# A change to a kernel

A Trainium2 kernel in raw Bass for eight cores. Each change is traced through the code before it is run; then its result is given, and at the end why.

## The inputs

From the reference program:

~~~python
kernel_name = 'mk_sandwich_d1_jaxref_1024_85deba'
def setup_inputs(seed: int = 0):
    np.random.seed(seed)
    _w = jnp.asarray
    def _L0_attn_setup():
        import jax, jax.numpy as jnp
        import numpy as np
        B, S, D = (4, 2048, 1024)
        KD, VD = (1024, 1024)
        key = jax.random.key(seed)
        ks = jax.random.split(key, 9)
        sc_in = 1.0 / np.sqrt(D)
        sc_v = 1.0 / np.sqrt(VD)
        return {'x': jax.random.normal(ks[0], (B, S, D), dtype=jnp.float32), 'Wq': jax.random.normal(ks[1], (KD, D), dtype=jnp.float32) * sc_in, 'bq': jax.random.normal(ks[2], (KD,), dtype=jnp.float32) * 0.01, 'Wk': jax.random.normal(ks[3], (KD, D), dtype=jnp.float32) * sc_in, 'bk': jax.random.normal(ks[4], (KD,), dtype=jnp.float32) * 0.01, 'Wv': jax.random.normal(ks[5], (VD, D), dtype=jnp.float32) * sc_in, 'bv': jax.random.normal(ks[6], (VD,), dtype=jnp.float32) * 0.01, 'Wo': jax.random.normal(ks[7], (D, VD), dtype=jnp.float32) * sc_v, 'bo': jax.random.normal(ks[8], (D,), dtype=jnp.float32) * 0.01}
    _L0_attn_in = _L0_attn_setup()
    def _L0_ffn_setup():
        import jax, jax.numpy as jnp
        import numpy as np
        INT4_QMAX = 7.0
        def simulate_quantize_int4(w):
            scale = jnp.max(jnp.abs(w)) / INT4_QMAX
            q = jnp.clip(jnp.round(w / scale), -8.0, 7.0)
            return q * scale
        key = jax.random.key(seed)
        k_x, k_w, k_bias, k_a, k_b = jax.random.split(key, 5)
        d_in, features, rank = (1024, 1024, 16)
        x = jax.random.normal(k_x, (4, 8192, d_in), dtype=jnp.float32)
        kernel = jax.random.normal(k_w, (d_in, features), dtype=jnp.float32)
        bias = jax.random.normal(k_bias, (features,), dtype=jnp.float32)
        a = jax.random.normal(k_a, (d_in, rank), dtype=jnp.float32) * (1.0 / np.sqrt(d_in))
        b = jax.random.normal(k_b, (rank, features), dtype=jnp.float32) * 0.01
        return {'x': x, 'kernel': kernel, 'bias': bias, 'a': a, 'b': b}
    _L0_ffn_in = _L0_ffn_setup()
    _d = {
        "L0_attn_x": _L0_attn_in["x"],
        "L0_attn_Wq": _L0_attn_in["Wq"],
        "L0_attn_bq": _L0_attn_in["bq"],
        "L0_attn_Wk": _L0_attn_in["Wk"],
        "L0_attn_bk": _L0_attn_in["bk"],
        "L0_attn_Wv": _L0_attn_in["Wv"],
        "L0_attn_bv": _L0_attn_in["bv"],
        "L0_attn_Wo": _L0_attn_in["Wo"],
        "L0_attn_bo": _L0_attn_in["bo"],
        "L0_ffn_kernel": _L0_ffn_in["kernel"],
        "L0_ffn_bias": _L0_ffn_in["bias"],
        "L0_ffn_a": _L0_ffn_in["a"],
        "L0_ffn_b": _L0_ffn_in["b"],
    }
    _x0 = _d["L0_attn_x"]
    _d["L0_attn_x"] = jax.random.normal(jax.random.fold_in(jax.random.key(seed), 1), (16, 4096, 1024), dtype=_x0.dtype)
    del _x0
    return _d
~~~

## The kernel

This version passes the check below. Parts that the changes do not touch are left out, as marked.

~~~python
import numpy as np
from contextlib import ExitStack
import concourse.bass as bass
import concourse.mybir as mybir
from concourse.bass_utils import run_bass_kernel_spmd
F32 = mybir.dt.float32
BF16 = mybir.dt.bfloat16
AF = mybir.ActivationFunctionType
ALU = mybir.AluOpType
AX = mybir.AxisListType
D = 1024
SEQ = 4096
NSEQ = 2
EPS = 1e-5
NEGBIG = -1.0e30
MAGIC = 12582912.0
AORD = [(1, g) for g in range(7, -1, -1)] + [(0, g) for g in range(7, -1, -1)]
NA = 4 * len(AORD)
def a_steps():
    out = []
    for k in range(8):
        out.append(("WL", k, 0))
# ... lines 23 to 84 left out
ASTEPS = a_steps()
JDONE = {_n: _i + 1 for _i, _n in enumerate(st[1] for st in ASTEPS if st[0] == "J")}
BORD = [(0, t) for t in (19, 31, 10, 30, 0, 29, 11, 28, 1, 27, 12, 26, 2, 25, 13, 24, 3, 23, 14, 22, 4, 21, 9, 20, 5, 18, 8, 17,
# ... lines 88 to 90 left out
FIRST = {}
# ... lines 92 to 94 left out
LAST = {_g: max(_i for _i, (_s, _t) in enumerate(BORD) if _s == 0 and _t >= 4 * _g) for _g in range(8)}
RELOAD = {}
# ... lines 97 to 99 left out
def pieces(i):
    n = BORD[i][1] + 1
    return [(0, n)] if n <= 12 else [(0, n // 2), (n // 2, n)]
NB = len(BORD)
NPC = [len(pieces(i)) for i in range(NB)]
CP = [sum(NPC[:i]) for i in range(NB + 1)]
NCH = [(t + 4) // 4 for _, t in BORD]
CS = [sum(NCH[:i]) for i in range(NB + 1)]
def slot_of(seq, g):
    return g if seq == 0 else 7 - g
def pair_ring():
    uses = [("u", 0)]
    for st in ASTEPS:
        if st[0] == "bo":
            uses.append(("bo", 0))
        elif st[0] in ("N", "V"):
            uses.append((st[0], st[1]))
    return uses
PUSE = pair_ring()
PNUM = {k: n for n, k in enumerate(PUSE)}
def build_nc():
    nc = bass.Bass("TRN2", target_bir_lowering=False, dynamic_dma_scratch_size=1024)
    x_in = nc.dram_tensor("x", [NSEQ, SEQ, D], F32, kind="ExternalInput").ap()
    w_h = {n: nc.dram_tensor(n, [D, D], F32, kind="ExternalInput").ap()
           for n in ("wv", "woT", "fk")}
    w_h.update({n: nc.dram_tensor(n, [2, 4, 128, 1024], F32, kind="ExternalInput").ap() for n in ("wq", "wk")})
    bc_h = {n: nc.dram_tensor(n, [128, 8], F32, kind="ExternalInput").ap() for n in ("bq", "bk", "bv")}
    bo_h = nc.dram_tensor("bo", [128, D], F32, kind="ExternalInput").ap()
    fbias_h = nc.dram_tensor("fbias", [1, D], F32, kind="ExternalInput").ap()
    fa_h = nc.dram_tensor("fa", [128, 128], F32, kind="ExternalInput").ap()
    fb_h = nc.dram_tensor("fb", [16, D], F32, kind="ExternalInput").ap()
    y_out = nc.dram_tensor("y", [NSEQ, SEQ, D], F32, kind="ExternalOutput").ap()
    g_scr = nc.dram_tensor("g_scr", [NSEQ, 32, 128, 1024], BF16, kind="Internal").ap()
    h_scr = nc.dram_tensor("h_scr", [8, 128, 4096], BF16, kind="Internal").ap()
    v_scr = nc.dram_tensor("v_scr", [8, 128, 4096], BF16, kind="Internal").ap()
# ... lines 135 to 139 left out
    with ExitStack() as ctx:
        ec = ctx.enter_context
        def sb(name, cols, dt, parts=128):
            return ec(nc.sbuf_tensor(name, [parts, cols], dt))
        def over(name, cols, dt):
            with nc.sbuf_tensor(name, [128, cols], dt) as t:
                pass
            return t
        with nc.sbuf_tensor("wqb", [128, 8192], BF16) as wqb, nc.sbuf_tensor("wkb", [128, 8192], BF16) as wkb:
            pass
        with nc.sbuf_tensor("wvb", [128, 8192], BF16) as wvb, nc.sbuf_tensor("hP2", [128, 4096], BF16) as hP2:
            pass
        with nc.sbuf_tensor("under_xe", [128, 16384], BF16), nc.sbuf_tensor("xe", [128, 4096], F32) as xe:
            pass
        with nc.sbuf_tensor("fbst", [128, 1024], F32) as fbst:
# ... lines 155 to 157 left out
        V = sb("V", 8 * 4096, BF16)
        woTb = over("woTb", 8192, BF16)
        W = sb("W", 8192, BF16)
        with nc.sbuf_tensor("M", [128, 8192], BF16) as M:
            with nc.sbuf_tensor("hP", [128, 4096], BF16) as hP, nc.sbuf_tensor("bkB", [128, 1024], BF16) as bkB, \
                    nc.sbuf_tensor("bvB", [128, 1024], BF16) as bvB, nc.sbuf_tensor("bqb", [128, 8], BF16) as bqb:
                pass
            with nc.sbuf_tensor("N", [128, 8192], BF16) as N, nc.sbuf_tensor("Gst", [128, 4096], BF16) as Gst, \
                    nc.sbuf_tensor("u", [128, 1024], F32) as u, nc.sbuf_tensor("h", [128, 3072], BF16) as h:
                pass
        SA = sb("SA", 4096, F32)
        P = sb("P", 4096, BF16)
        PT = sb("PT", 2 * 4096, BF16)
        h2 = sb("h2", 2 * 1024, BF16)
        h2T = sb("h2T", 2 * 1024, BF16)
        ec(nc.sbuf_tensor("gap", [128, 1024], BF16))
        a_f = over("a_f", 128, F32)
        with nc.sbuf_tensor("junk", [128, 1024], BF16) as junk, nc.sbuf_tensor("boT", [128, 1024], F32) as boT:
# ... lines 176 to 193 left out
        def ps(name, cols, dt):
            return ec(nc.psum_tensor(name, [128, cols], dt))
        def bank_of_two_kinds(name):
            with nc.psum_tensor(name, [128, 1024], BF16) as t:
                pass
            return t
# ... lines 200 to 204 left out
        O = ps("O", 1024, F32)
        with nc.psum_tensor("T2", [128, 1024], BF16) as T2, nc.psum_tensor("T3", [128, 1024], BF16) as T3:
            pass
        F = ps("F", 1024, F32)
        TP = (T0, T1, T2, T3, T0, T2, T3, T0)
        SR, PP = (S0, S1, S2), (O, F)
        MB = (S0[:], S1[:], S2[:], X0[:], O[:, 0:512], O[:, 512:1024], F[:, 0:512], F[:, 512:1024])
        def sem(name):
            return ec(nc.semaphore(name))
# ... lines 214 to 262 left out
        def sA(n, lo, hi=None):
            b = (n % 4) * 24
            return stA[:, b + lo:b + (lo + 1 if hi is None else hi)]
        def sB(i, lo, hi=None):
            b = (i % 4) * 64
            return st[:, b + lo:b + (lo + 1 if hi is None else hi)]
        def xs(i):
            return xr[:, (i % 4) * 1024:(i % 4 + 1) * 1024]
        def xa(n):
            return xe[:, (n - 4) * 1024:(n - 3) * 1024] if 4 <= n < 8 else xs(n)
        def gq(i):
            return h2[:, 0:1024] if i == 1 else Gq[:, (i % 3) * 1024:(i % 3 + 1) * 1024]
        def hs(n):
            if n < 4:
                return hP[:, n * 1024:(n + 1) * 1024]
            if n < 8:
                return hP2[:, (n - 4) * 1024:(n - 3) * 1024]
            return h[:, (n % 3) * 1024:(n % 3 + 1) * 1024]
        def part(i, j, hh):
            o = 1024 * (4 * i + 2 * j + hh)
            return wst[:, o:o + 1024]
        def m_part(c, hh):
            return M[:, c * 1024 + hh * 512:c * 1024 + (hh + 1) * 512]
        def a_slot(n):
            seq, g = AORD[n // 4]
            return g, 4 * g + n % 4
        block = ec(nc.Block())
        def tensor_prog(t):
            def merge(k, c, hh):
                mm = t.matmul(out=MB[c % 4 + 4 * hh], lhsT=wqb[:, k * 1024 + c * 128:k * 1024 + (c + 1) * 128],
                              rhs=wkb[:, k * 1024 + hh * 512:k * 1024 + (hh + 1) * 512], start=(k == 0), stop=(k == 7))
                if k == 7:
                    mm.then_inc(m_d, 1)
# ... lines 296 to 347 left out
        def tp_free(e, n):
            if n % 2:
                e.wait_ge(tp_evv, n // 2 + 1)
            else:
                e.wait_ge(tp_eva, n // 2 + 1)
# ... lines 353 to 389 left out
                elif c == 0:
                    for k in range(4):
                        t.wait_ge(hx_tr[k], 16 * (a - 1))
                for dc in range(8):
                    mm = t.matmul(out=SR[n % 3][:], lhsT=M[:, dc * 1024 + c * 128:dc * 1024 + (c + 1) * 128],
                                  rhs=hT[:, g * 4096 + dc * 512:g * 4096 + (dc + 1) * 512],
                                  start=(dc == 0), stop=(dc == 7))
                mm.then_inc(g_d, 1)
            elif kind == "bo":
                num = PNUM["bo", 0]
                pair_free(t, num)
                tp_free(t, 5)
                tp_free(t, 6)
                t.wait_ge(casto_d, 8)
                for hh in range(2):
                    for k in range(8):
                        mm = t.matmul(out=PP[num % 2][:, hh * 512:(hh + 1) * 512], lhsT=bvB[:, k * 128:(k + 1) * 128],
                                      rhs=woTb[:, k * 1024 + hh * 512:k * 1024 + (hh + 1) * 512],
                                      start=(k == 0), stop=(k == 7))
                mm.then_inc(bo_d, 1)
            elif kind == "N":
                num = PNUM["N", a]
                pair_free(t, num)
                t.wait_ge(castv_d, 8)
                for k in range(8):
                    for hh in range(2):
                        mm = t.matmul(out=PP[num % 2][:, hh * 512:(hh + 1) * 512],
                                      lhsT=wvb[:, k * 1024 + a * 128:k * 1024 + (a + 1) * 128],
                                      rhs=woTb[:, k * 1024 + hh * 512:k * 1024 + (hh + 1) * 512],
                                      start=(k == 0), stop=(k == 7))
                mm.then_inc(n_d, 1)
            elif kind == "V":
                n = a
                num = PNUM["V", n]
                g, tt = a_slot(n)
                pair_free(t, num)
                for dc in range(8):
                    if n == 0:
                        t.wait_ge(n_ev, dc + 1)
                    for hh in range(2):
                        mm = t.matmul(out=PP[num % 2][:, hh * 512:(hh + 1) * 512],
                                      lhsT=hT[:, g * 4096 + dc * 512 + (n % 4) * 128:g * 4096 + dc * 512 + (n % 4 + 1) * 128],
                                      rhs=N[:, dc * 1024 + hh * 512:dc * 1024 + (hh + 1) * 512],
                                      start=(dc == 0), stop=(dc == 7))
                mm.then_inc(v_d, 1)
            elif kind == "Q":
                if a == 0:
                    t.wait_ge(fs_d, 1)
                    t.transpose(out=X0[0:1, 0:128], in_=fq[:, 8:9], identity=identf[:]).then_inc(fq_d, 1)
                else:
                    t.wait_ge(ones_d, 1)
                    t.wait_ge(fs_d, 5)
                    t.matmul(out=X0[:, 128:130], lhsT=onesf[0:1, 0:128], rhs=fq[0:1, 12:14],
                             start=True, stop=True).then_inc(fq_d, 1)
        def ffn_bank(i, hh):
            if i in (NB - 4, NB - 1):
                return SR[hh][:]
            return (O if i == NB - 3 else F)[:, hh * 512:(hh + 1) * 512]
        def values_pair(i):
            return F if i == NB - 1 else O
        def pt_use(i, p):
            return sum(NPC[j] > p for j in range(i % 2, i, 2))
        def scores(t, i):
            seq, tile = BORD[i]
            t.wait_ge(gq_ld[i % 3], 16 * (i // 3 + 1))
            for c in range(NCH[i]):
                j = CS[i] + c
                wd = min(512, 128 * (tile + 1) - 512 * c)
                sl = slot_of(seq, c)
                if j < 3:
                    t.wait_ge(g_ev, 126 + j)
                else:
                    t.wait_ge(abs_d, j - 2)
                if seq and FIRST[seq, c] == i:
                    t.wait_ge(hl_ld[sl], 16)
                for dc in range(8):
                    mm = t.matmul(out=SR[(j + 2) % 3][:, 0:wd], lhsT=gq(i)[:, dc * 128:(dc + 1) * 128],
                                  rhs=hT[:, sl * 4096 + dc * 512:sl * 4096 + dc * 512 + wd],
                                  start=(dc == 0), stop=(dc == 7))
                mm.then_inc(s_d, 1)
        def values(t, i):
            seq, tile = BORD[i]
            if i == NB - 1:
                t.wait_ge(z_d, NB - 4)
            elif i:
                t.wait_ge(x1_d, i)
            else:
                t.wait_ge(v_ev, NA)
            for h0, h1 in ((0, 1), (1, 2)) if i == NB - 1 else ((0, 2),):
                for blk in range(tile + 1):
                    for p, (lo, hi) in enumerate(pieces(i)):
                        if blk == lo:
                            t.wait_ge(pt_tr[i % 2][p], 16 * (pt_use(i, p) + 1))
                    sl = slot_of(seq, blk // 4)
                    if seq and blk % 4 == 0 and FIRST[seq, blk // 4] == i:
                        t.wait_ge(vl_ld[sl], 16)
                    for hh in range(h0, h1):
                        mm = t.matmul(out=values_pair(i)[:, hh * 512:(hh + 1) * 512],
                                      lhsT=PT[:, (i % 2) * 4096 + blk * 128:(i % 2) * 4096 + (blk + 1) * 128],
                                      rhs=V[:, sl * 4096 + (blk % 4) * 1024 + hh * 512:sl * 4096 + (blk % 4) * 1024 + (hh + 1) * 512],
                                      start=(blk == 0), stop=(blk == tile))
                mm.then_inc(pv_d, 1)
        def ffn(t, i):
            o = (i % 2) * 1024
            t.wait_ge(h2_tr[i % 2], 16 * (i // 2 + 1))
            if i:
                t.wait_ge(xa_ev, i)
            for dc in range(8):
                q = 32 * (dc % 4)
                mm = t.matmul(out=X0[q:q + 32, 0:128], lhsT=a_bf[:, dc * 32:(dc + 1) * 32],
                              rhs=h2T[:, o + dc * 128:o + (dc + 1) * 128], start=(dc < 4), stop=(dc >= 4),
                              tile_position=(0, q))
            mm.then_inc(xp_d, 1)
            if i == NB - 4:
                t.wait_ge(abs_d, CS[NB])
            elif i == NB - 3:
                t.wait_ge(x1_d, NB - 1)
            elif i == NB - 2:
                t.wait_ge(x1_d, NB)
            elif i == NB - 1:
                t.wait_ge(z_d, NB - 3)
            elif i:
                t.wait_ge(z_d, i)
            else:
                t.wait_ge(v_ev, NA)
                t.wait_ge(fw_d, 8)
                t.wait_ge(fb4_d, 1)
            for h0, h1 in ((0, 1), (1, 2)) if i == NB - 1 else ((0, 2),):
                for dc in range(8):
                    for hh in range(h0, h1):
                        t.matmul(out=ffn_bank(i, hh), lhsT=h2T[:, o + dc * 128:o + (dc + 1) * 128],
                                 rhs=W[:, dc * 1024 + hh * 512:dc * 1024 + (hh + 1) * 512], start=(dc == 0), stop=False)
                t.wait_ge(xa_ev, i + 1)
                for hh in range(h0, h1):
                    mm = t.matmul(out=ffn_bank(i, hh), lhsT=xaT[:, (i % 2) * 128:(i % 2 + 1) * 128],
                                  rhs=B4[:, hh * 512:(hh + 1) * 512], start=False, stop=True)
                mm.then_inc(ff_d, 1)
        def vector_prog(v):
            v.memset(a_bf[:], 0.0).then_inc(bias_d, 1)
            for i in range(4):
                cast_q(v, i, 0)
            m_evac_v(v, 1, 0)
            m_evac_v(v, 3, 0)
            v.wait_ge(cst_ld, 16 * 7)
            v.wait_ge(bias_d, 1)
            v.tensor_copy(out=a_bf.ap().rearrange("p (dc r) -> p dc r", r=32)[:, :, 0:16],
                          in_=a_f.ap().rearrange("p (dc r) -> p dc r", r=16)).then_inc(bias_d, 1)
            v.tensor_copy(out=bqb[:], in_=bcol[:, 0:8]).then_inc(bias_d, 1)
            for dst, c0 in ((bkB, 8), (bvB, 16)):
                r = v.tensor_copy(out=dst.ap().rearrange("p (k j) -> p k j", k=8),
                                  in_=bcol[:, c0:c0 + 8].unsqueeze(2).to_broadcast([128, 8, 128]))
            r.then_inc(bias_d, 1)
            cast_q(v, 0, 1)
            cast_q(v, 1, 1)
            m_evac_v(v, 1, 1)
            m_evac_v(v, 3, 1)
            cast_q(v, 2, 1)
            cast_q(v, 3, 1)
            v.tensor_copy(out=identb[:], in_=identf[:]).then_inc(idb_d, 1)
            stats(v, 0)
            m_evac_v(v, 5, 0)
            m_evac_v(v, 7, 0)
            stats(v, 1)
            m_evac_v(v, 5, 1)
            stats(v, 2)
            stats(v, 3)
            m_evac_v(v, 7, 1)
            first_t_evac(v, 1)
            v.wait_ge(gc_d, 1)
            v.tensor_scalar_mul(out=g0[:], in0=S0[:, 0:9], scalar1=1.0 / 32.0).then_inc(gc_ev, 1)
            stats(v, 4)
            stats(v, 5)
            first_t_evac(v, 3)
            stats(v, 6)
            stats(v, 7)
            v.wait_ge(u_d, 1)
            v.tensor_scalar_mul(out=u[:], in0=O[:], scalar1=1.0 / 32.0).then_inc(u_ev, 1)
            for step in ASTEPS:
                vector_a(v, *step)
            for i in range(NB):
                first = i + 1 >= NB or BORD[i + 1][1] < 2
                early = first or NCH[i + 1] <= 3
                here = i >= 2 and i < NB - 2
                if 0 <= i - 1:
                    attn_stats(v, i - 1)
                    if first and here:
                        xa_evac(v, i - 2)
                    attn_out(v, i - 1)
                    if early and not first and here:
                        xa_evac(v, i - 2)
                    attn_out2(v, i - 1)
                if i + 1 < NB:
                    row_max(v, i + 1, i - 2 if here and not early else None)
                if here:
                    ffn_out(v, i - 2)
            attn_stats(v, NB - 1)
            xa_evac(v, NB - 4)
            attn_out(v, NB - 1)
            attn_out2(v, NB - 1)
            xa_evac(v, NB - 3)
            ffn_out(v, NB - 4)
            xa_evac(v, NB - 2)
            ffn_out(v, NB - 3)
            xa_evac(v, NB - 1)
            ffn_stats(v, NB - 2)
            ffn_sum(v, NB - 2)
            ffn_stats(v, NB - 1)
            ffn_sum(v, NB - 1)
        def cast_q(v, i, hh):
            if hh:
                v.wait_ge(qh_ld[i], 16)
            else:
                v.wait_ge(w_ld[2 * i], 16)
            for k in (2 * i, 2 * i + 1):
                v.tensor_copy(out=wqb[:, k * 1024 + 512 * hh:k * 1024 + 512 * hh + 512],
                              in_=part(i, 0, hh)[:, (k % 2) * 512:(k % 2) * 512 + 512]).then_inc(castq_d, 1)
        def m_done(c, hh):
            return (c // 4) * 8 + 4 * hh + c % 4 + 1
        def m_evac_v(v, c, hh):
            v.wait_ge(m_d, m_done(c, hh))
            v.tensor_scalar_mul(out=m_part(c, hh), in0=MB[c % 4 + 4 * hh], scalar1=1.0 / 32.0).then_inc(m_evv, 1)
        def first_t_evac(e, n):
            e.wait_ge(tp_d, n + 1)
            g = AORD[n // 4][1]
            dst = hT[:, g * 4096:(g + 1) * 4096].rearrange("p (dc j) -> p dc j", dc=8)[:, :, (n % 4) * 128:(n % 4 + 1) * 128]
            src = TP[n].ap().rearrange("p (dc j) -> p dc j", dc=8)
            if n % 2:
                e.tensor_copy(out=dst, in_=src).then_inc(tp_evv, 1)
            else:
                e.activation(out=dst, in_=src, func=AF.Identity, scale=1.0).then_inc(tp_eva, 1)
        def stats(v, n):
            xt = xa(n)
            if 4 <= n < 8:
                v.wait_ge(xe_ld[n - 4], 16)
            else:
                v.wait_ge(x_ld[n % 4], 16 * (n // 4 + (n < 4)))
            if n >= 4:
                v.wait_ge(h_d, n - 3)
            v.bn_stats(out=sA(n, 0, 6), in_=xt[:, 0:512])
            v.bn_stats(out=sA(n, 6, 12), in_=xt[:, 512:1024]).then_inc(a_bn, 1)
            v.wait_ge(a_bn, n + 1)
            v.bn_aggr(out=sA(n, 12, 14), in_=sA(n, 0, 12)).then_inc(a_ag, 1)
        def vector_a(v, kind, a=0, c=0):
            if kind == "L":
                stats(v, a)
            elif kind == "PT" and a % 2:
                first_t_evac(v, a)
            elif kind == "S":
                row_max(v, a, None)
            elif kind == "C" and c == 0 and a % 2:
                merge_cast(v, a, c)
            elif kind == "J":
                n = a
                seq, g = AORD[n // 4]
                tt = 4 * g + n % 4
                v.wait_ge(h_d, n + 1)
                v.wait_ge(u_ev, 1)
                if JDONE[n] > 1:
                    v.wait_ge(c_d, JDONE[n] - 1)
                    v.wait_ge(c0_d, JDONE[n] - 1)
                else:
                    v.wait_ge(bias_d, 4)
                v.scalar_tensor_tensor(out=junk[:], in0=hs(n), scalar=1.0, in1=u[:],
                                       op0=ALU.mult, op1=ALU.mult, accum_out=sA(n, 16)).then_inc(c_d, 1)
                v.wait_ge(c_d, JDONE[n])
                v.wait_ge(gc_ev, 1)
                v.tensor_add(out=cq[:, seq * 32 + tt:seq * 32 + tt + 1], in0=sA(n, 16), in1=g0[:, 8:9]).then_inc(c0_d, 1)
            elif kind == "bo":
                v.wait_ge(bo_d, 1)
                v.wait_ge(bo_ld, 16)
                v.tensor_add(out=boT[:], in0=PP[PNUM["bo", 0] % 2][:], in1=boT[:]).then_inc(bo_ev, 1)
            elif kind == "V":
                n = a
                seq, g = AORD[n // 4]
                tt = 4 * g + n % 4
                v.wait_ge(v_d, n + 1)
                if n == 0:
                    v.wait_ge(bo_ev, 1)
                if seq == 0 and n % 4 == 0:
                    v.wait_ge(vs_st[g], 16)
                v.tensor_add(out=V[:, tt * 1024:(tt + 1) * 1024], in0=PP[PNUM["V", n] % 2][:],
                             in1=boT[:]).then_inc(v_ev, 1)
                if n == 0:
                    v.wait_ge(n_d, 8)
                    v.memset(fbst[:], 0.0).then_inc(fz_d, 1)
            elif kind == "fkmax":
                v.wait_ge(w_ld[a], 48)
                v.tensor_reduce(out=fq[:, a:a + 1], in_=wst[:, a * 1024:(a + 1) * 1024], axis=AX.X, op=ALU.max,
                                apply_absolute_value=True).then_inc(fm_d, 1)
                if a == 0:
                    v.wait_ge(fm_d, 8)
                    v.tensor_reduce(out=fq[:, 8:9], in_=fq[:, 0:8], axis=AX.X, op=ALU.max).then_inc(fs_d, 1)
            elif kind == "Q" and a == 0:
                v.wait_ge(fq_d, 1)
                v.tensor_reduce(out=fq[0:1, 9:10], in_=X0[0:1, 0:128], axis=AX.X, op=ALU.max).then_inc(fs_d, 1)
                v.wait_ge(fs_d, 2)
                v.reciprocal(out=fq[0:1, 10:11], in_=fq[0:1, 9:10]).then_inc(fs_d, 1)
                v.wait_ge(fs_d, 3)
                v.tensor_scalar_mul(out=fq[0:1, 12:13], in0=fq[0:1, 10:11], scalar1=7.0).then_inc(fs_d, 1)
                v.wait_ge(fs_d, 4)
                v.tensor_scalar(out=fq[0:1, 13:14], in0=fq[0:1, 12:13], scalar1=fq[0:1, 12:13], scalar2=EPS,
                                op0=ALU.mult, op1=ALU.mult).then_inc(fs_d, 1)
            elif kind == "Q":
                v.wait_ge(fq_d, 2)
                v.tensor_copy(out=fq[:, 16:18], in_=X0[:, 128:130]).then_inc(fs_d, 1)
                v.wait_ge(fs_d, 6)
            elif kind == "ZB":
                v.wait_ge(fb_ld, 80)
                v.tensor_scalar_mul(out=B4[:], in0=fbst[:], scalar1=fq[:, 16:17]).then_inc(fb4_d, 1)
            elif kind == "Z":
                v.tensor_scalar(out=wst[:, a * 1024:(a + 1) * 1024], in0=wst[:, a * 1024:(a + 1) * 1024],
                                scalar1=fq[:, 16:17], scalar2=MAGIC, op0=ALU.mult, op1=ALU.add).then_inc(fz_d, 1)
                v.wait_ge(fz_d, 9 - a)
                v.tensor_scalar(out=W[:, a * 1024:(a + 1) * 1024], in0=wst[:, a * 1024:(a + 1) * 1024],
                                scalar1=MAGIC, scalar2=7.0, op0=ALU.subtract, op1=ALU.min).then_inc(fw_d, 1)
        def row_max(v, i, xa):
            seq, tile = BORD[i]
            for c in range(NCH[i]):
                wd = min(512, 128 * (tile + 1) - 512 * c)
                if c == NCH[i] - 1 and xa is not None:
                    xa_evac(v, xa)
                v.wait_ge(abs_d, CS[i] + c + 1)
                if c == NCH[i] - 1:
                    dg = SA[:, tile * 128:(tile + 1) * 128]
                    v.tensor_add(out=dg, in0=dg, in1=mask[:]).then_inc(mk_d, 1)
                    v.wait_ge(mk_d, i + 1)
                v.reduce_max(out=sB(i, 54 + c), in_=SA[:, c * 512:c * 512 + wd], axis=AX.X).then_inc(mx_d, 1)
            v.wait_ge(mx_d, CS[i + 1])
            if NCH[i] > 1:
                v.reduce_max(out=sB(i, 53), in_=sB(i, 54, 54 + NCH[i]), axis=AX.X).then_inc(mm_d, 1)
                src = sB(i, 53)
            else:
                v.tensor_copy(out=sB(i, 53), in_=sB(i, 54)).then_inc(mm_d, 1)
                src = sB(i, 53)
            v.wait_ge(mm_d, i + 1)
            v.tensor_scalar_mul(out=sB(i, 62), in0=src, scalar1=-1.0).then_inc(nm_d, 1)
        def xa_evac(v, i):
            v.wait_ge(xp_d, i + 1)
            if i >= 2:
                v.wait_ge(ff_d, i - 1)
            v.tensor_scalar_add(out=xaT[:, (i % 2) * 128:(i % 2 + 1) * 128], in0=X0[:, 0:128],
                                scalar1=one16[:]).then_inc(xa_ev, 1)
        def attn_stats(v, i):
            v.wait_ge(pv_d, i + 1)
            v.bn_stats(out=sB(i, 0, 6), in_=values_pair(i)[:, 0:512])
            if i == NB - 1:
                v.wait_ge(pv_d, NB + 1)
            v.bn_stats(out=sB(i, 6, 12), in_=values_pair(i)[:, 512:1024]).then_inc(ob_d, 1)
            v.wait_ge(ob_d, i + 1)
            v.bn_aggr(out=sB(i, 12, 14), in_=sB(i, 0, 12)).then_inc(oa_d, 1)
        def attn_out(v, i):
            v.wait_ge(x_ld[i % 4], 16 * ((NA + i) // 4))
            v.wait_ge(or_d, i + 1)
            v.scalar_tensor_tensor(out=xs(i), in0=values_pair(i)[:], scalar=sB(i, 15), in1=xs(i), op0=ALU.mult,
                                   op1=ALU.add).then_inc(x1_d, 1)
        def attn_out2(v, i):
            v.wait_ge(x1_d, i + 1)
            v.bn_stats(out=sB(i, 20, 26), in_=xs(i)[:, 0:512])
            v.bn_stats(out=sB(i, 26, 32), in_=xs(i)[:, 512:1024]).then_inc(xb_d, 1)
            v.wait_ge(xb_d, i + 1)
            v.bn_aggr(out=sB(i, 32, 34), in_=sB(i, 20, 32)).then_inc(xg_d, 1)
        def ffn_stats(v, i):
            v.wait_ge(ff_d, i + 1)
            v.bn_stats(out=sB(i, 36, 42), in_=ffn_bank(i, 0))
            if i == NB - 1:
                v.wait_ge(ff_d, NB + 1)
            v.bn_stats(out=sB(i, 42, 48), in_=ffn_bank(i, 1)).then_inc(fb_d, 1)
            v.wait_ge(fb_d, i + 1)
            v.bn_aggr(out=sB(i, 48, 50), in_=sB(i, 36, 48)).then_inc(fg_d, 1)
        def ffn_sum(v, i):
            v.wait_ge(fr_d, i + 1)
            if i not in (NB - 4, NB - 1):
                v.scalar_tensor_tensor(out=xs(i), in0=(O if i == NB - 3 else F)[:], scalar=sB(i, 50), in1=xs(i), op0=ALU.mult,
                                       op1=ALU.add).then_inc(z_d, 1)
                return
            for hh in range(2):
                xh = xs(i)[:, hh * 512:(hh + 1) * 512]
                r = v.scalar_tensor_tensor(out=xh, in0=ffn_bank(i, hh), scalar=sB(i, 50), in1=xh, op0=ALU.mult, op1=ALU.add)
                if hh or i == NB - 1:
                    r.then_inc(z_d, 1)
        def ffn_out(v, i):
            ffn_stats(v, i)
            ffn_sum(v, i)
        def scalar_prog(s):
            for dst, src in ((mask, mask_h), (a_f, fa_h), (one16, one16_h), (identf, ident_f_h)):
                s.dma_start(out=dst[:], in_=src).then_inc(cst_ld, 16)
            for i, n in enumerate(("bq", "bk", "bv")):
                s.dma_start(out=bcol[:, 8 * i:8 * i + 8], in_=bc_h[n]).then_inc(cst_ld, 16)
            s.wait_ge(ones_d, 1)
            s.activation(out=fq[:, 31:32], in_=mhalf[:], func=AF.Identity, scale=1.0)
            for i in range(4):
                cast_k(s, i, 0)
            cast_k(s, 0, 1)
            m_evac_s(s, 0, 0)
            m_evac_s(s, 2, 0)
            for i in range(1, 4):
                cast_k(s, i, 1)
            m_evac_s(s, 0, 1)
            m_evac_s(s, 2, 1)
            m_evac_s(s, 4, 0)
            m_evac_s(s, 6, 0)
            m_evac_s(s, 4, 1)
            ln1(s, 0)
            ln1(s, 1)
            m_evac_s(s, 6, 1)
            ln1(s, 2)
            first_t_evac(s, 0)
            ln1(s, 3)
# ... lines 798 to 828 left out
        def finish_y(s, i):
            s.wait_ge(z_d, i + 1)
            s.wait_ge(cf_d, i + 1)
            s.activation(out=xs(i), in_=xs(i), func=AF.Identity, bias=sB(i, 52), scale=1.0).then_inc(y_d, 1)
            seq, tile = BORD[i]
            s.wait_ge(y_d, i + 1)
            s.dma_start(out=y_out[seq, tile * 128:(tile + 1) * 128, :], in_=xs(i)).then_inc(dram_st[i % 4], 16)
        def reload(s, sl, values):
            s.wait_ge(pv_d, LAST[sl] + 1)
            if values:
                s.wait_ge(vs_st[7 - sl], 16)
                s.dma_start(out=V[:, sl * 4096:(sl + 1) * 4096], in_=v_scr[7 - sl]).then_inc(vl_ld[sl], 16)
            else:
                s.wait_ge(hs_st[7 - sl], 16)
                s.dma_start(out=hT[:, sl * 4096:(sl + 1) * 4096], in_=h_scr[7 - sl]).then_inc(hl_ld[sl], 16)
        def cast_k(s, i, hh):
            if hh:
                s.wait_ge(kh_ld[i], 16)
            else:
                s.wait_ge(w_ld[2 * i + 1], 16)
            for k in (2 * i, 2 * i + 1):
                s.activation(out=wkb[:, k * 1024 + 512 * hh:k * 1024 + 512 * hh + 512],
                             in_=part(i, 1, hh)[:, (k % 2) * 512:(k % 2) * 512 + 512], func=AF.Identity,
                             scale=1.0).then_inc(castk_d, 1)
        def m_evac_s(s, c, hh):
            s.wait_ge(m_d, m_done(c, hh))
            s.activation(out=m_part(c, hh), in_=MB[c % 4 + 4 * hh], func=AF.Identity, scale=1.0 / 32.0).then_inc(m_eva, 1)
        def ln1(s, n):
            s.wait_ge(a_nb, n + 1)
            if n == 4:
                s.wait_ge(gc_d, 1)
            if n >= 11:
                s.wait_ge(hx_tr[(n - 3) % 4], 16 * ((n - 3) // 4 - 1))
                s.wait_ge(c_d, JDONE[n - 3])
            s.activation(out=hs(n), in_=xa(n),
                         func=AF.Identity, bias=sA(n, 15), scale=sA(n, 14)).then_inc(h_d, 1)
# ... lines 865 to 903 left out
        def scores_abs(s, i, c):
            seq, tile = BORD[i]
            j = CS[i] + c
            wd = min(512, 128 * (tile + 1) - 512 * c)
            s.wait_ge(s_d, j + 1)
            if c == 0:
                if i:
                    s.wait_ge(exp_d, CP[i])
                else:
                    s.wait_ge(c0_d, NA)
            s.activation(out=SA[:, c * 512:c * 512 + wd], in_=SR[(j + 2) % 3][:, 0:wd], func=AF.Abs,
                         bias=cq[:, seq * 32 + tile:seq * 32 + tile + 1], scale=1.0).then_inc(abs_d, 1)
        def softmax(s, i):
            s.wait_ge(nm_d, i + 1)
            for p, (lo, hi) in enumerate(pieces(i)):
                if p == 0 and i:
                    for q in range(NPC[i - 1]):
                        s.wait_ge(pt_tr[(i - 1) % 2][q], 16 * (pt_use(i - 1, q) + 1))
                s.activation(out=P[:, lo * 128:hi * 128], in_=SA[:, lo * 128:hi * 128], func=AF.Exp, bias=sB(i, 62),
                             scale=1.0, accum_out=sB(i, (63, 17)[p])).then_inc(exp_d, 1)
# ... lines 924 to 979 left out
        def xa_load(sp, n):
            seq, g = AORD[n // 4]
            tt = 4 * g + n % 4
            if n >= 8:
                sp.wait_ge(h_d, n - 3)
            ld = xe_ld[n - 4] if 4 <= n < 8 else x_ld[n % 4]
            sp.dma_start(out=xa(n), in_=x_in[seq, tt * 128:(tt + 1) * 128, :]).then_inc(ld, 16)
        def g_store(e, a, pr):
            seq, g = AORD[a]
            e.dma_start(out=g_scr[seq, 4 * g:4 * g + 4, :, pr * 256:(pr + 1) * 256].rearrange("tl p j -> p tl j"),
                        in_=Gst[:, pr * 1024:(pr + 1) * 1024].rearrange("p (tl j) -> p tl j", tl=4)).then_inc(dram_st[pr], 16)
        def merge_load(sp, k, j):
            if j == 0:
                sp.wait_ge(castq_d, 16)
            sp.wait_ge(castk_d, 16)
            sp.dma_start(out=wst[:, (2 * k + j) * 1024:(2 * k + j + 1) * 1024],
                         in_=w_h["woT" if j else "wv"][k * 128:(k + 1) * 128, :]).then_inc(w_ld[2 * k + j], 16)
        def merge_cast(e, k, j):
            e.wait_ge(w_ld[2 * k + j], 32 if 2 * k + j < 8 else 16)
            if j == 0:
                e.wait_ge(u_d, 1)
            e.tensor_copy(out=(woTb if j else wvb)[:, k * 1024:(k + 1) * 1024],
                          in_=wst[:, (2 * k + j) * 1024:(2 * k + j + 1) * 1024]).then_inc(casto_d if j else castv_d, 1)
        def x_load(sp, i):
            seq, tile = BORD[i]
            sp.dma_start(out=xs(i), in_=x_in[seq, tile * 128:(tile + 1) * 128, :]).then_inc(x_ld[i % 4], 16)
        def stored(i):
            seq, tile = BORD[i]
            return AORD.index((seq, tile // 4)) + 1
        def g_load(sp, i):
            seq, tile = BORD[i]
            sp.dma_start(out=gq(i), in_=g_scr[seq, tile]).then_inc(gq_ld[i % 3], 16)
# ... lines 1012 to 1078 left out
        def ln1_scale(g, n):
            g.wait_ge(a_ag, n + 1)
            if n >= 4:
                g.wait_ge(h_d, n - 3)
            g.tensor_scalar_add(out=sA(n, 17), in0=sA(n, 13), scalar1=EPS).then_inc(a_ve, 1)
            g.wait_ge(a_ve, n + 1)
            g.tensor_tensor(out=sA(n, 14), in0=sA(n, 17), in1=mhalf[:], op=ALU.pow).then_inc(a_r, 1)
            g.wait_ge(a_r, n + 1)
            g.tensor_scalar(out=sA(n, 15), in0=sA(n, 12), scalar1=sA(n, 14), scalar2=-1.0, op0=ALU.mult,
                            op1=ALU.mult).then_inc(a_nb, 1)
# ... lines 1089 to 1112 left out
        def ffn_scale(g, i):
            g.wait_ge(fg_d, i + 1)
            g.tensor_add(out=sB(i, 53), in0=sB(i, 49), in1=fq[:, 17:18]).then_inc(fv_d, 1)
            g.wait_ge(fv_d, i + 1)
            g.tensor_tensor(out=sB(i, 50), in0=sB(i, 53), in1=mhalf[:], op=ALU.pow).then_inc(fr_d, 1)
            g.wait_ge(fr_d, i + 1)
            g.tensor_scalar(out=sB(i, 51), in0=sB(i, 48), scalar1=sB(i, 50), scalar2=-1.0, op0=ALU.mult,
                            op1=ALU.mult).then_inc(fn_d, 1)
            g.wait_ge(fn_d, i + 1)
            g.tensor_add(out=sB(i, 52), in0=sB(i, 51), in1=sB(i, 16)).then_inc(cf_d, 1)
# ... lines 1123 to 1128 left out
_CACHE = {}
def lay_out(inputs):
    def f32(name):
        return np.ascontiguousarray(np.asarray(inputs[name], dtype=np.float32))
    def cols(name):
        return np.ascontiguousarray(f32(name).reshape(8, 128).T)
    def halves(name):
        return np.ascontiguousarray(f32(name).reshape(4, 2, 128, 2, 512).transpose(3, 0, 2, 1, 4).reshape(2, 4, 128, 1024))
# ... lines 1137 to 1163 left out
~~~

## The check

Each version is built for the chip and then run in the instruction-level simulator with its race detector on. The run must end, and the outputs must be finite and agree with the reference within bounds. A version can fail by a data race, a semaphore race, a deadlock, NaN or inf, wrong values, a read of memory that it has not written, or a refusal by the build. The simulator fills memory that was never written with NaN and refuses most reads of bytes that still belong to an earlier tile. The race detector takes semaphore waits and drains, with what follows from them, as order. Queue order serves between TensorE's matmuls and transposes, except in the row-tile case below; on another engine it does not order a compute instruction's write after an earlier compute instruction's read, whatever the distance. It also counts as data races, when nothing orders them, two engines on one PSUM bank and 32-partition quadrant, reads included; two matmuls from different row tiles of one tiling mode into one bank and quadrant; and two Pool instructions in which different Q7 cores both read or both write the same 16 partitions, the cores being counted from each operand's start partition. A wait on an engine's compute instruction covers its earlier compute instructions. Most reads of SBUF or PSUM bytes last written under another tensor's name are refused, padding included.

## Change 1, to the kernel above

~~~diff
--- before.py
+++ after.py
@@ -587,14 +587,15 @@
             attn_out(v, NB - 1)
             attn_out2(v, NB - 1)
             xa_evac(v, NB - 3)
-            ffn_out(v, NB - 4)
+            ffn_stats(v, NB - 4)
             xa_evac(v, NB - 2)
-            ffn_out(v, NB - 3)
+            ffn_sum(v, NB - 4)
+            ffn_stats(v, NB - 3)
             xa_evac(v, NB - 1)
+            ffn_sum(v, NB - 3)
             ffn_stats(v, NB - 2)
+            ffn_stats(v, NB - 1)
             ffn_sum(v, NB - 2)
-            ffn_stats(v, NB - 1)
-            ffn_sum(v, NB - 1)
         def cast_q(v, i, hh):
             if hh:
                 v.wait_ge(qh_ld[i], 16)
~~~

### Trace

1. The diff has one hunk, at the tail of `vector_prog`.
   - `ffn_out(v, NB - 4)` becomes `ffn_stats(v, NB - 4)`, and `ffn_sum(v, NB - 4)` goes after `xa_evac(v, NB - 2)`. This touches banks S0 and S1, `fb_d`, `fg_d`, `z_d` and `xs`.
   - `ffn_out(v, NB - 3)` is split the same way, its sum going after `xa_evac(v, NB - 1)`. This touches O.
   - `ffn_stats(v, NB - 1)` moves above `ffn_sum(v, NB - 2)`. This touches S0, S1 and F.
   - Two lines are removed at the end, `ffn_stats(v, NB - 1)` and `ffn_sum(v, NB - 1)`. Only the first of these is added back.

2. The new tail reads: stats(NB-4), xa_evac(NB-2), sum(NB-4), stats(NB-3), xa_evac(NB-1), sum(NB-3), stats(NB-2), stats(NB-1), sum(NB-2). The header's 14 and 15 lines agree with that list: three context lines, nine calls, three context lines. No call with NB-1 reaches `ffn_sum`: the loop calls `ffn_out(v, i - 2)` only for `i < NB - 2`, so it ends at NB-5.

3. Does postponing sum(NB-4) block TensorE before `xa_evac(NB-2)`? That call waits for `xp_d` at NB-1 and `ff_d` at NB-3. `ffn(NB-2)` increments `xp_d` after `h2_tr` and `xa_ev` at NB-2, the latter supplied by xa_evac(NB-3). `values(NB-1)` waits for `z_d` at NB-4, which the loop's sum(NB-5) supplies. `ffn(NB-3)` waits for `x1_d` at NB-1. None of these printed waits needs sum(NB-4).

4. Does `ffn(NB-1)` still find S0 and S1 free? It waits `t.wait_ge(z_d, NB - 3)`. The sums keep their order, so that value arrives with the second half of sum(NB-4), the only half there that increments. `ffn(NB-1)` raises `xp_d` before this wait, so xa_evac(NB-1) needs only `xp_d` at NB and `ff_d` at NB-2. The S0 and S1 reuse stays ordered.

5. Are xaT and X0 reused safely? xa_evac(NB-2) writes half (NB-2)%2 after `ff_d` reaches NB-3, meaning `ffn(NB-4)` has finished with that half. xa_evac(NB-1) does the same with `ffn(NB-3)`. X0 is rewritten only after `xa_ev`. Closed by those waits.

6. Does stats(NB-1) ahead of sum(NB-2) hang or mix statistics? It waits for `ff_d` at NB and NB+1. `ffn(NB-1)` makes two `ff_d` increments through its two half loops, behind `z_d` at NB-3 and `xa_ev` at NB, both already supplied. `sB` has four sets indexed by `i % 4`, so NB-4 to NB-1 use distinct ones. `fb_d` and `fg_d` still rise in tile order. The F bank of NB-2 keeps its data, since `ffn(NB-1)` writes SR banks.

7. What does removing sum(NB-1) do to `z_d`? Every printed `z_d` increment is in `ffn_sum`. Tiles 0 to NB-5 give NB-4; sum(NB-4) gives NB-3; sum(NB-3) NB-2; sum(NB-2) NB-1. In the passing code, sum(NB-1) adds two more through `if hh or i == NB - 1`, ending at NB+1. The new total stops at NB-1.

8. Who waits for the missing increments? `finish_y` has `s.wait_ge(z_d, i + 1)`, which for i = NB-1 asks for NB. The calls, and any separate half-tile form for the last tile, lie in the partly omitted `scalar_prog`. The per-half increments made only for NB-1 are consistent with waits at NB and NB+1. Either form finds `z_d` stuck at NB-1, and nothing on VectorE follows to raise it. ScalarE then stays at that wait and the last tile's store never issues.

9. Could the last tile be finished without `z_d`? Then `xs(NB-1)` would hold only the attention sum without the scaled FFN product, giving wrong values. The printed output path in `finish_y` has the wait, so the hang comes first.

10. Omitted lines of the scalar and Pool programs decide whether some earlier ScalarE wait also conflicts with the later sums; that is not settled here and would also show as a hang. The printed waits show the reordering itself sound. The certain fault is the dropped `ffn_sum(v, NB - 1)`: on every schedule `z_d` ends one short of NB. The forecast is that the run stops with ScalarE waiting on `z_d` for the last output tile.

Verdict before the run: it deadlocks (chance of passing: 2 in 100).

### Result

The version deadlocked.

~~~text
DeadlockException: Deadlock detected!
simulate(): machine quiescent with 5 timeline(s) still parked — deadlock:
  Core 0: ACT is stuck at I-15592 (EventSemaphore, just before kernel.py:829): z_d (Sem253) is 63 and must be >= 64. Everything found on this core that adds to it has run; DVE I-13338 (TensorScalarPtr, kernel.py:763) is the last in program order.
  Core 0: DVE is stuck at I-18778 (EventSemaphore, just after kernel.py:763): barrier_Pool_Activation_PE_DVE_SP_release (Sem97) is 0 and must be >= 1. PL I-18783 (EventSemaphore) would add 4, but comes 1 instruction after I-18782, where PL is stuck.
  Core 0: SP is stuck at I-16739 (EventSemaphore, just before kernel.py:977): y_d (Sem255) is 63 and must be >= 64. ACT I-15593 (Activation, kernel.py:829) would add 1, but comes 1 instruction after I-15592, where ACT is stuck; 1 more instruction would add to it.
  Core 0: PL is stuck at I-18782 (EventSemaphore, just after kernel.py:1123): barrier_Pool_Activation_PE_DVE_SP_gather (Sem96) is 2 and must be >= 4. ACT I-18773 (Drain, just after kernel.py:829) would add 1, but comes 5 instructions after I-15592, where ACT is stuck; 1 more instruction would add to it.
  Core 0: PE is stuck at I-18776 (EventSemaphore, just after kernel.py:524): barrier_Pool_Activation_PE_DVE_SP_release (Sem97) is 0 and must be >= 1. PL I-18783 (EventSemaphore) would add 4, but comes 1 instruction after I-18782, where PL is stuck.
~~~

## Trying a fix

Steps 7 and 8 found this fault. NB is 64: ACT is parked on `z_d` at 63, needing 64, at kernel.py:829. SP's wait for `y_d` at 64 and the barrier waits follow from it. The repair restores the dropped `ffn_sum(v, NB - 1)`, keeping the new order.

~~~diff
--- before.py
+++ after.py
@@ -597,4 +597,5 @@
             ffn_stats(v, NB - 1)
             ffn_sum(v, NB - 2)
+            ffn_sum(v, NB - 1)
         def cast_q(v, i, hh):
             if hh:
~~~

The restored call adds two increments, taking `z_d` from 63 to 65. It follows both statistics calls, so its reads of S0 and S1 stand behind `ff_d` at NB+1, and `fr_d` at NB depends only on work already issued. The stopped run passed all the reordered waits. The remaining risk is a race or wrong value in the last tile, which the deadlock could have hidden; left-out lines handle its halves. Chance of passing: 94 in 100.

The patched version passed the check.

The run confirms that the restored call ends the deadlock and that the kept reordering passes in the simulator; the patched version was not run on a chip. The patch cures the fault: the last tile regains its sum with that call's own wait for `fr_d`, and the new order of the other calls is kept. That "left-out lines handle its halves" was a guess at left-out lines and should read likely. The printed lines show no other place to mend.

## Why change 1 failed

The rule that decides the case comes from the code and the message: a wait for a count passes only if enough increments are made, in whatever order the calls stand. Before the change, the closing `ffn_sum(v, NB - 1)` supplied them and the last tile's scaled FFN sum. A chip would hang too: the Trainium skill's hang-debugging page names unsatisfiable semaphore waits as a cause.

The trace in hindsight. The forecast was right. Step 7 decided it, with step 2 showing that no other `ffn_sum` call reaches tile NB-1.

Step 8 and step 9 leaned on `finish_y` while the last tile's path likely lies in left-out lines. Step 8 kept both forms open; the message points, likely, to a separate two-part form.

The result settles that the last wait is real. The patched version, which keeps the reordering and restores only the sum, also settles the ordering doubts of steps 3 to 6 and the doubt in step 10 for the simulator.

To carry over. When a fused call at a kernel's tail is split and its parts interleaved, list the calls for each tile before and after, and recount the final value of every semaphore they raise against the largest wait on it.
